# Synchronising the Pool engine's clearing memsets with its low-part subtractions in the four-way scan phase

A Trainium2 kernel in raw Bass, reviewed for correctness before it was run.

## The reference

~~~python
import numpy as np
import jax
import jax.numpy as jnp
def _softmax(x, axis=-1):
    return jax.nn.softmax(x, axis=axis)
def _gelu(x):
    return jax.nn.gelu(x, approximate=True)
def _silu(x):
    return jax.nn.silu(x)
def _sigmoid(x):
    return jax.nn.sigmoid(x)
def _layernorm(x, axis=-1, eps=1e-5):
    m = jnp.mean(x, axis=axis, keepdims=True)
    v = jnp.var(x, axis=axis, keepdims=True)
    return (x - m) / jnp.sqrt(v + eps)
def _scatter_add(tgt, idx, src, axis=0):
    return tgt.at[idx].add(src)
def _segment_sum(src, seg, n):
    return jax.ops.segment_sum(src, seg, n)
kernel_name = 'mk_conv_preact_d2_conv_nchw48_2c24cf'
def setup_inputs(seed: int = 0):
    np.random.seed(seed)
    _w = jnp.asarray
    def _rec_inputs():
        import jax
        import jax.numpy as jnp
        _gk = jax.random.key(seed)
        x = -0.0002221 + 1 * jax.random.normal(jax.random.fold_in(_gk, 1), (2, 48, 512, 512), jnp.float32)
        return x
    x = _rec_inputs()
    def _L0_conv_setup():
        import jax, jax.numpy as jnp
        import numpy as np
        from jax import lax
        DIM = 48
        HEADS = 8
        NBLK = 4
        DN = ('NCHW', 'OIHW', 'NCHW')
        EPS = 1e-12
        def _to_blocks(t, b, heads, c, h1, w1, N):
            t = t.reshape(b, heads, c, h1, N, w1, N)
            t = t.transpose(0, 1, 2, 4, 6, 3, 5)
            return t.reshape(b, heads, c * N * N, h1 * w1)
        def _from_blocks(t, b, heads, c, h1, w1, N):
            t = t.reshape(b, heads, c, N, N, h1, w1)
            t = t.transpose(0, 1, 2, 5, 3, 6, 4)
            return t.reshape(b, heads * c, h1 * N, w1 * N)
        key = jax.random.key(seed)
        ks = jax.random.split(key, 5)
        return {'x': jax.random.normal(ks[0], (2, DIM, 512, 512), dtype=jnp.float32), 'qkv_w': jax.random.normal(ks[1], (3 * DIM, DIM, 1, 1), dtype=jnp.float32) * 0.05, 'dw_w': jax.random.normal(ks[2], (3 * DIM, 1, 3, 3), dtype=jnp.float32) * 0.05, 'proj_w': jax.random.normal(ks[3], (DIM, DIM, 1, 1), dtype=jnp.float32) * 0.05, 'temperature': jnp.ones((HEADS, 1, 1), dtype=jnp.float32)}
    _L0_conv_all = _L0_conv_setup()
    _L0_conv_in = {k: v for k, v in _L0_conv_all.items() if k in ('qkv_w', 'dw_w', 'proj_w', 'temperature', )}
    del _L0_conv_all
    def _L1_conv_setup():
        import jax, jax.numpy as jnp
        import numpy as np
        B, C, H, W = (32, 48, 64, 128)
        K = 5
        def _conv1d(x, w, b):
            y = jax.lax.conv_general_dilated(x, w, window_strides=(1,), padding=[(2, 2)], dimension_numbers=('NCH', 'OIH', 'NCH'))
            return y + b[None, :, None]
        key = jax.random.key(seed)
        ks = jax.random.split(key, 7)
        s = 0.02
        return {'x': jax.random.normal(ks[0], (B, C, H, W), dtype=jnp.float32), 'down_w': jax.random.normal(ks[1], (C, C, K), dtype=jnp.float32) * s, 'down_b': jax.random.normal(ks[2], (C,), dtype=jnp.float32) * s, 'right_w': jax.random.normal(ks[3], (C, C, K), dtype=jnp.float32) * s, 'right_b': jax.random.normal(ks[4], (C,), dtype=jnp.float32) * s, 'left_w': jax.random.normal(ks[5], (C, C, K), dtype=jnp.float32) * s, 'left_b': jax.random.normal(ks[6], (C,), dtype=jnp.float32) * s}
    _L1_conv_all = _L1_conv_setup()
    _L1_conv_in = {k: v for k, v in _L1_conv_all.items() if k in ('down_w', 'down_b', 'right_w', 'right_b', 'left_w', 'left_b', )}
    del _L1_conv_all
    return {
        "x": x,
        "L0_conv_qkv_w": _L0_conv_in["qkv_w"],
        "L0_conv_dw_w": _L0_conv_in["dw_w"],
        "L0_conv_proj_w": _L0_conv_in["proj_w"],
        "L0_conv_temperature": _L0_conv_in["temperature"],
        "L1_conv_down_w": _L1_conv_in["down_w"],
        "L1_conv_down_b": _L1_conv_in["down_b"],
        "L1_conv_right_w": _L1_conv_in["right_w"],
        "L1_conv_right_b": _L1_conv_in["right_b"],
        "L1_conv_left_w": _L1_conv_in["left_w"],
        "L1_conv_left_b": _L1_conv_in["left_b"],
    }
def reference(x, L0_conv_qkv_w, L0_conv_dw_w, L0_conv_proj_w, L0_conv_temperature, L1_conv_down_w, L1_conv_down_b, L1_conv_right_w, L1_conv_right_b, L1_conv_left_w, L1_conv_left_b):
    import jax
    import jax.numpy as jnp
    def _L0_conv_ref(x, qkv_w, dw_w, proj_w, temperature):
        import jax, jax.numpy as jnp
        import numpy as np
        from jax import lax
        DIM = 48
        HEADS = 8
        NBLK = 4
        DN = ('NCHW', 'OIHW', 'NCHW')
        EPS = 1e-12
        def _to_blocks(t, b, heads, c, h1, w1, N):
            t = t.reshape(b, heads, c, h1, N, w1, N)
            t = t.transpose(0, 1, 2, 4, 6, 3, 5)
            return t.reshape(b, heads, c * N * N, h1 * w1)
        def _from_blocks(t, b, heads, c, h1, w1, N):
            t = t.reshape(b, heads, c, N, N, h1, w1)
            t = t.transpose(0, 1, 2, 5, 3, 6, 4)
            return t.reshape(b, heads * c, h1 * N, w1 * N)
        b, _, h, w = x.shape
        N = NBLK
        h_pad = -h % N
        w_pad = -w % N
        if h_pad or w_pad:
            x = jnp.pad(x, ((0, 0), (0, 0), (0, h_pad), (0, w_pad)), mode='reflect')
        h_after, w_after = (h + h_pad, w + w_pad)
        h1, w1 = (h_after // N, w_after // N)
        qkv = lax.conv_general_dilated(x, qkv_w, (1, 1), 'VALID', dimension_numbers=DN)
        qkv = lax.conv_general_dilated(qkv, dw_w, (1, 1), ((1, 1), (1, 1)), dimension_numbers=DN, feature_group_count=3 * DIM)
        q, k, v = jnp.split(qkv, 3, axis=1)
        c = DIM // HEADS
        q = _to_blocks(q, b, HEADS, c, h1, w1, N)
        k = _to_blocks(k, b, HEADS, c, h1, w1, N)
        v = _to_blocks(v, b, HEADS, c, h1, w1, N)
        q = q / jnp.maximum(jnp.linalg.norm(q, axis=-1, keepdims=True), EPS)
        k = k / jnp.maximum(jnp.linalg.norm(k, axis=-1, keepdims=True), EPS)
        attn = jnp.einsum('bhcn,bhdn->bhcd', q, k) * temperature
        attn = jax.nn.softmax(attn, axis=-1)
        out = jnp.einsum('bhcd,bhdn->bhcn', attn, v)
        out = _from_blocks(out, b, HEADS, c, h1, w1, N)
        out = lax.conv_general_dilated(out, proj_w, (1, 1), 'VALID', dimension_numbers=DN)
        return out[:, :, :h, :w]
    def _L1_conv_ref(x, down_w, down_b, right_w, right_b, left_w, left_b):
        import jax, jax.numpy as jnp
        import numpy as np
        B, C, H, W = (32, 48, 64, 128)
        K = 5
        def _conv1d(x, w, b):
            y = jax.lax.conv_general_dilated(x, w, window_strides=(1,), padding=[(2, 2)], dimension_numbers=('NCH', 'OIH', 'NCH'))
            return y + b[None, :, None]
        Bb, Cc, Hh, Ww = x.shape
        def step(w, b):
            def f(carry, inp):
                nxt = inp + _conv1d(carry, w, b)
                return (nxt, nxt)
            return f
        xs = jnp.moveaxis(x, 2, 0)
        d0 = xs[0]
        _, d_rest = jax.lax.scan(step(down_w, down_b), d0, xs[1:])
        D = jnp.concatenate([d0[None], d_rest], 0)
        seq = jnp.concatenate([D[Hh - 3::-1], D[Hh - 1:Hh]], 0)
        u0 = D[Hh - 1]
        _, u_rest = jax.lax.scan(step(down_w, down_b), u0, seq)
        U = jnp.concatenate([u0[None], u_rest], 0)[::-1]
        ws = jnp.moveaxis(jnp.moveaxis(U, 0, 2), 3, 0)
        r0 = ws[0]
        _, r_rest = jax.lax.scan(step(right_w, right_b), r0, ws[1:])
        R = jnp.concatenate([r0[None], r_rest], 0)
        l0 = R[Ww - 1]
        _, l_rest = jax.lax.scan(step(left_w, left_b), l0, R[Ww - 2::-1])
        L = jnp.concatenate([l0[None], l_rest], 0)[::-1]
        return jnp.moveaxis(L, 0, 3)
    def _gn(v, G=16, eps=1e-5):
        B_, C_, H_, W_ = v.shape
        g = v.reshape(B_, G, C_ // G, H_, W_)
        m = jnp.mean(g, axis=(2, 3, 4), keepdims=True)
        s = jnp.var(g, axis=(2, 3, 4), keepdims=True)
        return ((g - m) / jnp.sqrt(s + eps)).reshape(v.shape)
    def _ln_c(v, eps=1e-6):
        m = jnp.mean(v, axis=1, keepdims=True)
        s = jnp.var(v, axis=1, keepdims=True)
        return (v - m) / jnp.sqrt(s + eps)
    def _ln_t(v, eps=1e-5):
        m = jnp.mean(v, axis=-1, keepdims=True)
        s = jnp.var(v, axis=-1, keepdims=True)
        return (v - m) / jnp.sqrt(s + eps)
    def _to_tokens(v):
        B_, C_, H_, W_ = v.shape
        return v.reshape(B_, C_, H_ * W_).transpose(0, 2, 1)
    def _from_tokens(t, like):
        B_, C_, H_, W_ = like.shape
        return t.transpose(0, 2, 1).reshape(B_, C_, H_, W_)
    x = x + _L0_conv_ref(_gn(x), L0_conv_qkv_w, L0_conv_dw_w, L0_conv_proj_w, L0_conv_temperature)
    x = x + _L1_conv_ref(_gn(x), L1_conv_down_w, L1_conv_down_b, L1_conv_right_w, L1_conv_right_b, L1_conv_left_w, L1_conv_left_b)
    return x
_drawn_inputs = setup_inputs
def setup_inputs(seed=0):
    import zlib
    import numpy as np
    out = dict(_drawn_inputs(seed))
    spreads = {'L0_conv_temperature': (1.0, 0.6)}
    factors = {'L0_conv_qkv_w': 8.0,
     'L0_conv_dw_w': 8.0,
     'L0_conv_proj_w': 8.0,
     'L1_conv_right_b': 4.413,
     'L1_conv_left_b': 3.663,
     'L1_conv_down_b': 3.069}
    for name, (base, spread) in spreads.items():
        noise = np.random.default_rng([zlib.crc32(name.encode()), seed]).standard_normal(out[name].shape)
        drawn = base * np.exp(spread * noise) if base else spread * noise
        out[name] = jnp.asarray(drawn.astype(out[name].dtype))
    for name, factor in factors.items():
        out[name] = (out[name] * factor).astype(out[name].dtype)
    return out
~~~

## The kernel before

This version failed with a data race:

~~~text
RaceCondition: Serialization hazard (Pool instruction with Q7 core 0 writing SBUF partitions 32-47 then Pool instruction with Q7 core 2 writing SBUF partitions 32-47): the earlier instruction is Pool instruction #10 and engine Pool is only synchronized with Pool instructions through #9 when the current instruction issues; two Q7 cores both reading, or both writing, the same 16 SBUF partitions at the same time can corrupt data and hang the Pool engine (seen on trn2 hardware). Make the Pool engine wait for the earlier instruction's completion before it issues the current one.
Earlier instruction:
I-16002 :  PL Memset out=[dt.float32@lines0_set+532480:[[16384, 32], [1, 8192]]] mode=Const constant=0  update:S[between_clear]++1
Current instruction:
I-16017 :  PL TensorTensor wait:S[state_done0]>=R[Pool_tmp_16013] out=[dt.float32r@lo_set+1:[[516, 112], [1, 256]]] in=[dt.float32@lines1_set:[[16384, 112], [1, 256]], dt.float32r@hi_set+1:[[1032, 112], [1, 256]]] op=AluOpType.subtract  update:S[lo_ready0]++1
~~~

Parts that the change does not touch are left out, as marked.

~~~python
from contextlib import ExitStack
import concourse.bass as bass
from concourse import mybir
F32 = mybir.dt.float32
F32R = mybir.dt.float32r
ALU = mybir.AluOpType
ACT = mybir.ActivationFunctionType
AX = mybir.AxisListType
B, C, H, W = 2, 48, 512, 512
HEADS = 8
HC = C // HEADS
N = 4
TOK = W // N
HD = HC * N * N
ODD = 64
PP = ODD + C
T = 16
G = H // T
NP = T // 2
NB = T // N
W2 = W // 2
K = 5
GN_EPS = 1e-5
WAYS = ("down", "up", "right", "left")
GROUP = C // 16
def flat(ap):
    return ap.rearrange("p a b -> p (a b)")
def program(nc, x, wqkv, dwqkv, projT, temp, down_w, down_b, right_w, right_b, left_w, left_b,
            gstat, gsel, g112, ident, out):
    def dram(name, shape):
        return nc.dram_tensor(name, shape, F32).ap()
# ... lines 32 to 37 left out
    with ExitStack() as whole:
        def sem(name):
            return whole.enter_context(nc.semaphore(name))
        def keep(name, shape, dt=F32):
            return whole.enter_context(nc.sbuf_tensor(name, shape, dt))
        x1_stats = keep("x1_stats", [PP, B, G * NP, 6])
        g112_sb = keep("g112_sb", [PP, PP])
        with ExitStack() as before_scan:
            def until_scan(name, shape, dt=F32):
                return before_scan.enter_context(nc.sbuf_tensor(name, shape, dt))
# ... lines 48 to 69 left out
def setup_and_stats(nc, sem, x, wqkv, dwqkv, gstat, gsel, g112, ident, tap_high, tap_low, edge_high, edge_low,
                    mean0, negmean0, g112_sb, eye):
    CH, FM = 8192, 512
    BC = 128
    NCH = B * C * H * W // BC // CH
    PER = CH // FM
    QKV = 3 * C
    xv = x.rearrange("b c h w -> (b c h w)").rearrange("(p n f) -> p n f", p=BC, f=CH)
    with ExitStack() as ctx:
        def sb(name, shape):
            return ctx.enter_context(nc.sbuf_tensor(name, shape, F32))
# ... lines 81 to 94 left out
        ps_mean = ctx.enter_context(nc.psum_tensor("ps_mean", [BC, 512], F32))
        ps_sel = ctx.enter_context(nc.psum_tensor("ps_sel", [128, 512], F32))
# ... lines 97 to 102 left out
        NPARAM = 4 + 2 * 5 + 8 + 12
# ... lines 104 to 184 left out
def attention(nc, sem, x, tap_high, tap_low, edge_high, edge_low, mean0, negmean0, temp, eye, v_blocks, attT):
    HQ = 2 * HEADS
    QKV = 3 * C
    NT = NB * G
    CASTS = N + 2
    EDGE = 64
    with ExitStack() as ctx:
        def sb(name, shape, dt=F32):
            return ctx.enter_context(nc.sbuf_tensor(name, shape, dt))
# ... lines 194 to 196 left out
        with ExitStack() as inner:
            def sbi(name, shape, dt=F32):
                return inner.enter_context(nc.sbuf_tensor(name, shape, dt))
            def psum(name, shape):
                return inner.enter_context(nc.psum_tensor(name, shape, F32))
# ... lines 202 to 224 left out
            LOADS = 9
# ... lines 226 to 239 left out
            with nc.Block() as block:
                @block.gpsimd
                def _(pool):
                    nc.gpsimd.memset(raw[:], 0.0)
                    nc.gpsimd.memset(raw_edge[:], 0.0)
# ... lines 245 to 497 left out
def softmax(nc, sem, sumsq, ones, gram_sb, temp, eye, attT):
    HQ = 2 * HEADS
    with ExitStack() as ctx:
        def sb(name, shape):
            return ctx.enter_context(nc.sbuf_tensor(name, shape, F32))
# ... lines 503 to 511 left out
        ps = ctx.enter_context(nc.psum_tensor("att_ps", [HD, 2, 512], F32))
# ... lines 513 to 580 left out
def mix_values(nc, sem, b, x, projT, eye, attT, v_blocks, x1_scan, x1_stats):
    NM = N * N // 2
    NBANK = 4
    with ExitStack() as ctx:
        def sb(name, shape):
            return ctx.enter_context(nc.sbuf_tensor(f"{name}_b{b}", shape, F32))
# ... lines 587 to 594 left out
        a_ps = ctx.enter_context(nc.psum_tensor(f"a_ps{b}", [TOK, 2, 512], F32))
        t_ps = ctx.enter_context(nc.psum_tensor(f"t_ps{b}", [PP, NM, TOK], F32))
        o_ps = ctx.enter_context(nc.psum_tensor(f"o_ps{b}", [PP, NBANK, 512], F32))
# ... lines 598 to 752 left out
def scans(nc, sem, weights, x1_stats, g112_sb, x1_scan, d_rows, u_cols, r_cols, l_rows):
    LP = W2
    RING = 8
    LEAD = 4
    NSETS = len(weights)
    TAPS_OF = {"down": 0, "up": 0, "right": 1, "left": 2}
    IN = {"down": 0, "up": 1, "right": 1, "left": 0}
    LOADS = {"down": 4, "up": 2, "right": 1, "left": 1}
    STORES = {"down": 1, "up": 2, "right": 1, "left": 4}
    KEPT = {"down": (0, 0), "up": (1, 1), "right": (1, 0), "left": (1, 1)}
    FIRST_RIGHT = 1 + 2 * B
    with ExitStack() as ctx:
        def sb(name, shape, dt=F32):
            return ctx.enter_context(nc.sbuf_tensor(name, shape, dt))
        def psum(name):
            return ctx.enter_context(nc.psum_tensor(name, [PP, B, 512], F32))
# ... lines 769 to 781 left out
        ps, ps_low, gn_ps = psum("scan_ps"), psum("scan_ps_low"), psum("gn1_ps")
        taps_clear, edges_clear, between_clear = sem("taps_clear"), sem("edges_clear"), sem("between_clear")
        params, taps_ready = sem("scan_params"), sem("taps_ready")
        mean_ready, group_mean, var_ready, group_var = (
# ... lines 786 to 824 left out
        with nc.Block() as block:
            @block.sync
            def _(sp):
# ... lines 828 to 857 left out
                    for b in range(B):
                        tile = leaving("up", s).rearrange("p (b c x) -> p b c x", b=B, c=W // T)[:, b]
                        sp.dma_start(u_cols[:, :, b, bass.ds(g * -NP + NP * (G - 1), NP)].rearrange("c p h t -> p c (h t)"),
                                     tile).then_inc(stored["up"][s], 16)
                def store_left(g, s):
                    all_laid("left", g)
                    for b in range(B):
                        for r in range(2):
                            tile = leaving("left", s)[ODD * r:ODD * r + C].rearrange("p (b g x) -> p b g x", b=B, g=G)[:, b]
                            sp.dma_start(l_rows[b, :, :, r, bass.ds(g * -1 + (G - 1), 1)].rearrange("c g w h t -> c g (w h t)"),
                                         tile).then_inc(stored["left"][s], 16)
                def every_store(way):
                    for s in range(2):
                        sp.wait_ge(stored[way][s], 16 * STORES[way] * (G // 2))
                def first_columns():
                    return arriving("right", 0).rearrange("p (b h t) -> p b h t", b=B, t=T)
                def hand_on(s):
                    all_laid("up", G - 2 + s)
                    rest = leaving("up", s).rearrange("p (b c h t) -> p b c h t", b=B, c=W // T, t=T)
                    for b in range(B):
                        sp.dma_start(first_columns()[:, b, NP * (1 - s):NP * (2 - s)].rearrange("p h t -> p (h t)"),
                                     rest[:, b, 0].rearrange("p h t -> p (h t)")).then_inc(first_right, 16)
                for s in range(2):
                    sp.wait_ge(between_clear, s + 1)
                    load_down(s, s)
                with sp.Fori(1, G // 2) as i:
                    for s in range(2):
                        consumed("down", 2 * i + s)
                        load_down(2 * i + s, s)
                        store_rows("down", d_rows, 2 * i + s - 2, s)
                for s in range(2):
                    store_rows("down", d_rows, G - 2 + s, s)
                for s in range(2):
                    sp.wait_ge(stored["down"][s], 16 * (G // 2 - 1))
                sp.dma_start(skipped[:].rearrange("p b n -> p (b n)"),
                             one(d_rows, G - 3)[:, :, T - 1].rearrange("g p b n -> (g p) (b n)")).then_inc(skipped_in, 16)
                every_store("down")
                for s in range(2):
                    consumed("up", 2 + s)
                    load_up(2 + s, s)
                    all_laid("up", s)
                    store_up(s, s)
                with sp.Fori(2, G // 2 - 1) as i:
                    for s in range(2):
                        consumed("up", 2 * i + s)
                        load_up(2 * i + s, s)
                        all_laid("up", 2 * i + s - 2)
                        store_up(2 * i + s - 2, s)
                for s in range(2):
                    consumed("up", G - 2 + s)
                    load_up(G - 2 + s, s, last=s == 1)
                    all_laid("up", G - 4 + s)
                    store_up(G - 4 + s, s)
                for b in range(B):
                    sp.wait_ge(rough_ready[b], states0("up") + T * (G - 1))
                for s in range(2):
                    sp.wait_ge(stored["up"][s], 16 * STORES["up"] * (G // 2 - 1))
                sp.dma_start(first_columns()[:, :, 2 * NP:], one(u_cols, 0)[:, :, :, 2 * NP:].rearrange("g p b h t -> (g p) b h t")
                             ).then_inc(first_right, 16)
                for s in range(2):
                    hand_on(s)
                    store_up(G - 2 + s, s)
                every_store("up")
                load_right(1, 1)
                with sp.Fori(1, G // 2) as i:
                    for s in range(2):
                        consumed("right", 2 * i + s)
                        load_right(2 * i + s, s)
                        store_rows("right", r_cols, 2 * i + s - 2, s)
                for s in range(2):
                    store_rows("right", r_cols, G - 2 + s, s)
                every_store("right")
                with sp.Fori(1, G // 2) as i:
                    for s in range(2):
                        consumed("left", 2 * i + s)
                        load_left(2 * i + s, s)
                        store_left(2 * i + s - 2, s)
                for s in range(2):
                    store_left(G - 2 + s, s)
                every_store("left")
            @block.tensor
            def _(pe):
                def steps(way, g, start):
                    high, low = w_hi[:, TAPS_OF[way]], w_lo[:, TAPS_OF[way]]
                    done = states0(way) + T * g
                    for k in range(start, 2 * T):
                        for b in range(B):
                            pe.wait_ge(hi_ready[b], done + k)
                            for shift in range(3):
                                last = nc.tensor.matmul(ps[:, b, 0:LP], high[:, shift], hi[:, b, (k - 1) % 2, shift:shift + LP],
                                                        start=shift == 0, stop=shift == 2)
                            last.then_inc(conv_done[b], 1)
                            pe.wait_ge(state_done[b], done + k)
                            for shift in range(3):
                                nc.tensor.matmul(ps_low[:, b, 0:LP], low[:, shift], hi[:, b, (k - 1) % 2, shift:shift + LP],
                                                 start=shift == 0, stop=False)
                            pe.wait_ge(lo_ready[b], done + k)
                            for shift in range(3):
                                last = nc.tensor.matmul(ps_low[:, b, 0:LP], high[:, shift], lo[:, b, shift:shift + LP],
                                                        start=False, stop=shift == 2)
                            last.then_inc(low_done[b], 1)
                pe.wait_ge(mean_ready, 1)
                nc.tensor.matmul(gn_ps[:, 0, 0:B], g112_sb[:], mean[:], start=True, stop=True).then_inc(group_mean, 1)
                pe.wait_ge(var_ready, 1)
                nc.tensor.matmul(gn_ps[:, 1, 0:B], g112_sb[:], var[:], start=True, stop=True).then_inc(group_var, 1)
                pe.wait_ge(taps_ready, 2)
                for way in WAYS:
                    steps(way, 0, 1)
                    with pe.Fori(1, G // 2) as i:
                        steps(way, 2 * i, 0)
            @block.vector
            def _(v):
                n = [0]
                def link(ins):
                    n[0] += 1
                    ins.then_inc(gn1_step, 1)
                    v.wait_ge(gn1_step, n[0])
                nc.vector.memset(w_sb[:], 0.0)
                nc.vector.memset(b_sb[:], 0.0).then_inc(taps_clear, 1)
                for b in range(B):
                    link(nc.vector.bn_aggr(mv[:, b], x1_stats[:, b]))
                nc.vector.tensor_copy(mean[:], mv[:, :, 0]).then_inc(mean_ready, 1)
                nc.vector.memset(hi[:].bitcast(F32), 0.0)
                nc.vector.memset(lo[:].bitcast(F32), 0.0).then_inc(edges_clear, 1)
                v.wait_ge(group_mean, 1)
                link(nc.vector.tensor_copy(gm[:], gn_ps[:, 0, 0:B]))
                link(nc.vector.tensor_tensor(off[:], mean[:], gm[:], ALU.subtract))
                link(nc.vector.tensor_tensor(off[:], off[:], off[:], ALU.mult))
                nc.vector.tensor_tensor(var[:], mv[:, :, 1], off[:], ALU.add).then_inc(var_ready, 1)
                v.wait_ge(group_var, 1)
                nc.vector.tensor_scalar(var[:], gn_ps[:, 1, 0:B], GN_EPS, None, ALU.add).then_inc(sum_ready, 1)
                v.wait_ge(root_ready, 1)
                inverse_root(nc, link, gn1_scale[:], var[:], root[:])
                nc.vector.scalar_tensor_tensor(gn1_bias[:], gm[:], -1.0, gn1_scale[:], ALU.mult, ALU.mult).then_inc(scale_ready, 1)
                v.wait_ge(params, 16 * NSETS * (2 * K + 2))
                nc.vector.tensor_copy(w_hi[:], w_sb[:]).then_inc(taps_ready, 1)
                v.wait_ge(taps_ready, 1)
                nc.vector.tensor_tensor(w_lo[:], w_sb[:], w_hi[:], ALU.subtract).then_inc(taps_ready, 1)
                def arrived(way, g, s, k, kept):
                    if way == "down":
                        if k % 2 == 0:
                            v.wait_ge(normed, T * g + k + 2)
                    elif kept and KEPT[way][s]:
                        if way == "up" and s == 1 and k == T - 1:
                            v.wait_ge(skipped_in, 16)
                    elif k == 0:
                        v.wait_ge(loaded[way][s], landed(way, g, s))
                def room(way, g, s, k, kept):
                    if way in laid:
                        if k % LEAD == 0:
                            v.wait_ge(laid[way], (T // LEAD) * g + k // LEAD - 1)
                    elif k == 0:
                        if not kept:
                            v.wait_ge(stored[way][s], 8 * STORES[way] * (g - s))
                        elif way == "right":
                            v.wait_ge(stored["up"][s], 16 * STORES["up"] * (G // 2))
                def steps(way, g, start, kept=False):
                    done = states0(way) + T * g
                    convs = convs0(way) + T * g
                    bias = b_sb[:, TAPS_OF[way]:TAPS_OF[way] + 1]
                    for k in range(start, 2 * T):
                        s = k // T
                        arrived(way, g + s, s, k % T, kept)
                        if not (kept and way in laid and k < RING):
                            room(way, g + s, s, k % T, kept)
                        for b in range(B):
                            v.wait_ge(conv_done[b], convs + k)
                            nc.vector.scalar_tensor_tensor(rough[:, b, k % 2], ps[:, b, 0:LP], bias, line(way, s, k % T, b, kept),
                                                           ALU.add, ALU.add).then_inc(rough_ready[b], 1)
                            v.wait_ge(low_done[b], convs + k)
                            v.wait_ge(rough_ready[b], done + k + 1)
                            nc.vector.tensor_tensor(state(way, s, k, b), ps_low[:, b, 0:LP], rough[:, b, k % 2],
                                                    ALU.add).then_inc(state_done[b], 1)
                for way in WAYS:
                    if way == "down":
                        arrived(way, 0, 0, 0, True)
                    elif way == "right":
                        v.wait_ge(first_right, 16 * FIRST_RIGHT)
                        room(way, 0, 0, 0, True)
                    else:
                        for b in range(B):
                            v.wait_ge(state_done[b], states0(way))
                    for b in range(B):
                        nc.vector.tensor_copy(rough[:, b, 0], line(way, 0, 0, b, True)).then_inc(rough_ready[b], 1)
                        nc.vector.tensor_copy(state(way, 0, 0, b), line(way, 0, 0, b, True)).then_inc(state_done[b], 1)
                    steps(way, 0, 1, True)
                    with v.Fori(1, G // 2) as i:
                        steps(way, 2 * i, 0)
            @block.gpsimd
            def _(pool):
                def steps(way, g):
                    done = states0(way) + T * g
                    for k in range(2 * T):
                        for b in range(B):
                            pool.wait_ge(hi_ready[b], done + k + 1)
                            pool.wait_ge(state_done[b], done + k + 1)
                            nc.gpsimd.tensor_tensor(lo[:, b, 1:LP + 1], state(way, k // T, k, b), hi[:, b, k % 2, 1:LP + 1],
                                                    ALU.subtract).then_inc(lo_ready[b], 1)
                for s in range(2):
                    nc.gpsimd.memset(arriving("down", s)[32:64], 0.0).then_inc(between_clear, 1)
                pool.wait_ge(edges_clear, 1)
                for way in WAYS:
                    with pool.Fori(0, G // 2) as i:
                        steps(way, 2 * i)
            @block.scalar
            def _(act):
                def normalise(s, k, n, b):
                    rows = arriving("down", s).rearrange("p (b t n) -> p b t n", b=B, t=T)[:, b, k:k + n]
                    return nc.scalar.activation(rows, rows, ACT.Identity, bias=gn1_bias[:, b:b + 1], scale=gn1_scale[:, b:b + 1])
                def lay(way, s, k, j):
                    b, m = (j // 4, j % 4) if way == "up" else (j // 2, j % 2)
                    at = RING - LEAD - k % RING
                    if way == "left":
                        to = leaving(way, s).rearrange("p (b n t) -> p b n t", b=B, t=T)[:, b, :, T - LEAD - k + 2 * m:T - LEAD - k + 2 * m + 2]
                        return nc.scalar.copy(to, ring[:, at + 2 * m:at + 2 * m + 2, b].rearrange("p t n -> p n t"))
                    r, q = m // 2, m % 2
                    h = (T - LEAD - k) // 2
                    tile = leaving(way, s).rearrange("p (b c h m q) -> p b h c m q", b=B, c=W // T, h=NP, q=2)
                    rows = ring[ODD * q:ODD * q + C, at + r:at + LEAD:2, b]
                    return nc.scalar.copy(tile[ODD * r:ODD * r + C, b, h:h + LEAD // 2, :, :, q],
                                          rows.rearrange("p t (c m) -> p t c m", c=W // T))
                def lay_block(way, g, s, k, at, of):
                    n_ops = 8 if way == "up" else 4
                    if at == 0 and k == 0 and not (isinstance(g, int) and g < 2):
                        act.wait_ge(stored[way][s], 8 * STORES[way] * (g - s))
                    if at == 0:
                        for b in range(B):
                            act.wait_ge(state_done[b], states0(way) + T * g + k + LEAD)
                    for j in range(n_ops * at // of, n_ops * (at + 1) // of):
                        ins = lay(way, s, k, j)
                    if at == of - 1:
                        ins.then_inc(laid[way], 1)
                def steps(way, g, first=False, last=False):
                    for k in range(2 * T):
                        for b in range(B):
                            act.wait_ge(rough_ready[b], states0(way) + T * g + k + 1)
                            nc.scalar.copy(hi[:, b, k % 2, 1:LP + 1], rough[:, b, k % 2]).then_inc(hi_ready[b], 1)
                            if way in laid and not (first and k < LEAD):
                                behind = k - LEAD - k % LEAD
                                gone, s = (g + behind // T, behind // T) if behind >= 0 else (g - 1, 1)
                                lay_block(way, gone, s, behind % T, 2 * (k % LEAD) + b, 2 * LEAD)
                        if way == "down":
                            ahead = k - k % 2 + LEAD
                            if ahead < 2 * T or not last:
                                s = (ahead // T) % 2
                                group = g + ahead // T
                                if ahead % T == 0 and k % 2 == 0:
                                    act.wait_ge(loaded[way][s], landed(way, group, s))
                                normalise(s, ahead % T, 2, k % 2).then_inc(normed, 1)
                act.wait_ge(taps_clear, 1)
                for n, (taps, bias) in enumerate(weights):
                    for r in range(2):
                        act.dma_start(b_sb[ODD * r:ODD * r + C, n:n + 1], bias).then_inc(params, 16)
                        for shift in range(3):
                            for q in range(2):
                                k = 2 * (shift - 1) + r - q + K // 2
                                if 0 <= k < K:
                                    act.dma_start(w_sb[ODD * r:ODD * r + C, n, shift, ODD * q:ODD * q + C],
                                                  taps[k]).then_inc(params, 16)
                act.wait_ge(sum_ready, 1)
                nc.scalar.activation(root[:], var[:], ACT.Sqrt).then_inc(root_ready, 1)
                act.wait_ge(edges_clear, 1)
                act.wait_ge(scale_ready, 1)
                act.wait_ge(loaded["down"][0], landed("down", 0, 0))
                for k in range(0, LEAD, 2):
                    for b in range(B):
                        normalise(0, k, 2, b).then_inc(normed, 1)
                for way in WAYS:
                    steps(way, 0, first=True)
                    with act.Fori(1, G // 2 - 1) as i:
                        steps(way, 2 * i)
                    steps(way, G - 2, last=True)
                    if way in laid:
                        for at in range(2 * LEAD):
                            lay_block(way, G - 1, 1, T - LEAD, at, 2 * LEAD)
def final_sum(nc, sem, x1_scan, l_rows, out):
    FP = 128
    RUN = T * W
    NCH = B * C * G // FP
    with ExitStack() as ctx:
        def sb(name, shape):
            return ctx.enter_context(nc.sbuf_tensor(name, shape, F32))
        xt = sb("fin_x", [FP, 2, 2, T, W2])
        lt = sb("fin_l", [FP, 2, 2, W // T, NP, T])
        o_t = sb("fin_out", [FP, 2, T, W])
        x_in = [sem(f"fin_x_in{s}") for s in range(2)]
        l_in = [sem(f"fin_l_in{s}") for s in range(2)]
        added = sem("fin_added")
        stored = [sem(f"fin_stored{s}") for s in range(2)]
        x_runs = x1_scan.rearrange("b c g q t w -> (b c g q t w)").rearrange("(j p f) -> j p f", p=FP, f=RUN)
        l_runs = l_rows.rearrange("b c g r w h t -> (b c g r w h t)").rearrange("(j p f) -> j p f", p=FP, f=RUN)
        o_runs = out.rearrange("b c h w -> (b c h w)").rearrange("(j p f) -> j p f", p=FP, f=RUN)
        with nc.Block() as block:
            @block.sync
            def _(sp):
                def load(j, s):
                    sp.dma_start(xt[:, s].rearrange("p q t w -> p (q t w)"),
                                 x_runs[bass.ds(j, 1)].rearrange("j p f -> (j p) f")).then_inc(x_in[s], 16)
                    sp.dma_start(lt[:, s].rearrange("p r c h t -> p (r c h t)"),
                                 l_runs[bass.ds(j, 1)].rearrange("j p f -> (j p) f")).then_inc(l_in[s], 16)
                for s in range(2):
                    load(s, s)
                with sp.Fori(1, NCH // 2) as i:
                    for s in range(2):
                        sp.wait_ge(added, 2 * i + s - 1)
                        load(2 * i + s, s)
            @block.scalar
            def _(act):
                def store(j, s):
                    act.wait_ge(added, j + 1)
                    act.dma_start(o_runs[bass.ds(j, 1)].rearrange("j p f -> (j p) f"),
                                  o_t[:, s].rearrange("p t w -> p (t w)")).then_inc(stored[s], 16)
                with act.Fori(0, NCH // 2) as i:
                    for s in range(2):
                        store(2 * i + s, s)
                for s in range(2):
                    act.wait_ge(stored[s], 16 * (NCH // 2))
            @block.vector
            def _(v):
                def add(j, s, first):
                    v.wait_ge(x_in[s], 8 * (j - s) + 16)
                    v.wait_ge(l_in[s], 8 * (j - s) + 16)
                    if not first:
                        v.wait_ge(stored[s], 8 * (j - s))
                    for r in range(2):
                        for q in range(2):
                            ins = nc.vector.tensor_tensor(
                                o_t[:, s, r:T:2, q:W:2].rearrange("p h (c m) -> p h c m", m=NP),
                                xt[:, s, q, r:T:2].rearrange("p h (c m) -> p h c m", m=NP),
                                lt[:, s, r, :, :, q:T:2].rearrange("p c h m -> p h c m"), ALU.add)
                    ins.then_inc(added, 1)
                for s in range(2):
                    add(s, s, True)
                with v.Fori(1, NCH // 2) as i:
                    for s in range(2):
                        add(2 * i + s, s, False)
def constants():
    import numpy as np
    parts = 128 // (B * 16)
    group = np.arange(128) // parts
    same = (group[:, None] == group[None, :]).astype(np.float32) / np.float32(parts)
    chan = np.arange(B * C) // GROUP
    gsel = np.zeros((128, 2, B, 128), np.float32)
    taps = np.concatenate([np.arange(32)] * 3 + [np.arange(32, C)] * 2)
    edge = np.concatenate([np.arange(32, C)] * 8)
    g112 = np.zeros((PP, PP), np.float32)
    for lay, of in enumerate((taps, edge)):
        for b in range(B):
            gsel[:, lay, b] = (group[:, None] == chan[None, b * C + of]) / np.float32(parts)
    own = (chan[:C, None] == chan[None, :C]).astype(np.float32) / np.float32(GROUP)
    for r in range(2):
        for q in range(2):
            g112[ODD * r:ODD * r + C, ODD * q:ODD * q + C] = own / 2
    return {"gstat": same, "gsel": gsel, "g112": g112, "ident": np.eye(TOK, dtype=np.float32)}
def kernel(**inputs):
    import numpy as np
    import concourse.bacc as bacc
    from concourse.bass_utils import run_bass_kernel_spmd as run
    a = {k: np.asarray(v) for k, v in inputs.items()}
    qkv = a["L0_conv_qkv_w"].reshape(3, HEADS, HC, C)
    dw = a["L0_conv_dw_w"].reshape(3, HEADS, HC, 3, 3)[..., ::-1]
    arrays = {
        "x": a["x"],
        "wqkv": np.concatenate([qkv[:2].transpose(3, 1, 0, 2).reshape(C, 2 * C), qkv[2].reshape(C, C).T], 1),
        "dwqkv": np.concatenate([dw[:2].transpose(3, 4, 1, 0, 2).reshape(3, 3, 2 * C),
                                 dw[2].transpose(2, 3, 0, 1).reshape(3, 3, C)], 2),
        "projT": a["L0_conv_proj_w"].reshape(C, C).T,
        "temp": a["L0_conv_temperature"].reshape(1, HEADS),
    }
    for way in ("down", "right", "left"):
        arrays[f"{way}_w"] = a[f"L1_conv_{way}_w"].transpose(2, 1, 0)
        arrays[f"{way}_b"] = a[f"L1_conv_{way}_b"].reshape(C, 1)
    arrays.update(constants())
    arrays = {k: np.ascontiguousarray(v) for k, v in arrays.items()}
    nc = bacc.Bacc("TRN2", target_bir_lowering=False, num_devices=1)
    args = {k: nc.dram_tensor(k, v.shape, mybir.dt.from_np(v.dtype), kind="ExternalInput").ap() for k, v in arrays.items()}
    out = nc.dram_tensor("out", (B, C, H, W), F32, kind="ExternalOutput").ap()
    program(nc, out=out, **args)
    r = run(nc, [arrays], core_ids=[0])
    return r.results[0]["out"]
~~~

## The change

The scan phase runs down, up, right and left recurrences. Each state is split into a rounded high part, made by ScalarE, and a low remainder, subtracted on GpSimd, so that float32r matmuls keep near-fp32 accuracy. Before the scan, GpSimd zeroes partitions 32 to 63 of both arriving line buffers. The change makes GpSimd wait until both memsets have completed before it starts the 112-partition subtractions, because the two kinds of instruction give the same partitions to different Q7 cores.

~~~diff
--- before.py
+++ after.py
@@ -1054,8 +1054,9 @@
                             nc.gpsimd.tensor_tensor(lo[:, b, 1:LP + 1], state(way, k // T, k, b), hi[:, b, k % 2, 1:LP + 1],
                                                     ALU.subtract).then_inc(lo_ready[b], 1)
                 for s in range(2):
                     nc.gpsimd.memset(arriving("down", s)[32:64], 0.0).then_inc(between_clear, 1)
+                pool.wait_ge(between_clear, 2)
                 pool.wait_ge(edges_clear, 1)
                 for way in WAYS:
                     with pool.Fori(0, G // 2) as i:
                         steps(way, 2 * i)
~~~

## The check

The check is the build for the chip, then a run in the instruction-level simulator with its race detector on. The run must end, and the outputs must be finite and agree with the reference within bounds. The ways it can end:

A. it passes
B. a data race: two accesses to the same memory (SBUF, PSUM or DRAM) that nothing orders, a PSUM bank conflict among them
C. a semaphore race: a wait that different increments can meet, or an increment or clear that is not ordered with a wait and can change what the wait sees
D. deadlock or hang: instructions wait on each other for ever, whether the build finds the cycle, the simulator stops, or the run times out
E. NaN or inf turns up in an output or on the way
F. wrong values: finite, but they differ from the reference by more than the check allows
G. a read of memory that was never written or still holds another tile's data, or an access out of bounds
H. the build refuses the kernel: no space, an operand or instruction that the hardware rules do not allow, or a check of the builder such as low-precision accumulation
I. the chip stops the program with an error

## The review, before the run

**The changed line.** The only increments of `between_clear` are the two memsets, so `pool.wait_ge(between_clear, 2)` means both have completed. SP waits for 1 and then 2 on the same counter, which stays consistent. The memsets start at partition 32, so core 0 writes partitions 32-47. The subtractions start at 0, so core 2 does. The Trainium skill's GPSIMD Engine Reference says consecutive Pool instructions do not act as a barrier between cores, so this wait is what was missing. Later Pool instructions all cover 112 partitions from 0, so the core mapping stays fixed. The reported hazard is closed, with no deadlock.

**Found safe**
- `ps`: conv k waits `hi_ready >= done + k`, which follows the read of `ps` for state k-1.
- `ps_low`: its first matmul waits `state_done >= done + k`. Each b has its own bank and one open group.
- `rough`, two slots: conv k waits for hi of k-1, so ScalarE has finished with slot k-2.
- `lo`, one slot: Pool waits `state_done`, which follows `low_done`, PE's last read.
- `normed`: 4 + 512 - 4 = 512 increments; the largest wait is 16·31 + 14 + 2 = 512.
- `laid`: 7 + 15·8 + 1 = 128 blocks per way. Block n waits for n-1, which frees an 8-deep ring.
- `stored`: `8 * STORES * (g - s)` counts all earlier groups of that slot. No later store can be in flight, since it needs the group now waiting.
- `first_right`: 1 + 2 + 2 = 5 DMAs, and the wait is 80.
- `final_sum`: load j waits for j-1 adds; 24 chunks balance.
- Conv gain is about 0.02·sqrt(240) = 0.31, so the recurrences are stable. The hi/lo split keeps precision.

**Least trusted: `hi` where one way ends and the next begins.** ScalarE writes `hi[:, b, k % 2]`. Its readers are PE and also Pool, through `hi[:, b, k % 2, 1:LP + 1]`. ScalarE never waits on `lo_ready`; only PE does. In steady state, the write for state j+2 follows conv j+2. On PE that conv comes after the low matmuls of step j+1, which waited for the lo of state j.

Each way has 512 states but only 511 convs, because its state 0 is a vector copy. With down as states 0-511, up's first two states are 512 and 513:
- Pool's subtraction for state 511, b=0 reads `hi[:, 0, 1]`, since k = 31.
- ScalarE's copy for state 513, b=0 (up, k = 1) overwrites `hi[:, 0, 1]`.
- That copy waits `rough_ready[0] >= 514`, which needs up's first conv on b=0.
- That conv waits only `hi_ready[0] >= 513`. The last lo waits on PE before it were `lo_ready[0] >= 511` and `lo_ready[1] >= 511`, which cover Pool through state 510.
- PE's wait `lo_ready[0] >= 513` comes after this conv.
- VectorE waits only `state_done` at the switch. `arrived` adds nothing at k = 1 for up, and `room` is skipped because `kept and way in laid and k < RING`.

So nothing orders Pool's read of state 511, b=0 before ScalarE's write. ScalarE's knowledge of Pool is short by exactly one instruction. For b=1 the gap closes: PE has passed `lo_ready[0] >= 513` by then, and Pool issues state 511 b=1 before state 512 b=0.

Pool will normally finish well before the overwrite, so values would look right. The earlier message, however, judges by what an engine is synchronised with, so timing gives no cover. The same gap recurs at up to right and right to left. A wait on `lo_ready[b] >= states0(way)` before the next way overwrites that slot would close it.

**Not visible.** `arriving`, `line` and `consumed` are left out, so the slot order for kept lines in up and left cannot be checked. Most of those uses come later than the hazard above.

A 14%, B 75%, C 3%, D 3%, E 1%, F 2%, G 1%, H 0.5%, I 0.5%

Forecast: B

## The result

The version failed with a data race.

~~~text
RaceCondition: Single-core race (core 0)
WRITE(lo) without proper synchronization with prior op WRITE(lo) which is Pool instruction #1049, but this WRITE is only synchronized with Pool instructions through #1048.
Prior Instruction I-16266 :  PL TensorTensor wait:S[state_done0]>=R[Pool_tmp_16262] out=[dt.float32r@lo_set+1:[[516, 112], [1, 256]]] in=[dt.float32@lines1_set+15872:[[16384, 112], [1, 256]], dt.float32r@hi_set+259:[[1032, 112], [1, 256]]] op=AluOpType.subtract  update:S[lo_ready0]++1
Current Instruction I-16285 :  PL TensorTensor wait:S[state_done0]>=R[Pool_tmp_16281] out=[dt.float32r@lo_set+1:[[516, 112], [1, 256]]] in=[dt.float32@ring_set+3584:[[4096, 112], [1, 256]], dt.float32r@hi_set+1:[[1032, 112], [1, 256]]] op=AluOpType.subtract  update:S[lo_ready0]++1
~~~

## The repair

A later version passed the same check. Against the failing version:

~~~diff
--- before.py
+++ after.py
@@ -1052,18 +1052,21 @@
                             pool.wait_ge(hi_ready[b], done + k + 1)
                             pool.wait_ge(state_done[b], done + k + 1)
                             nc.gpsimd.tensor_tensor(lo[:, b, 1:LP + 1], state(way, k // T, k, b), hi[:, b, k % 2, 1:LP + 1],
                                                     ALU.subtract).then_inc(lo_ready[b], 1)
                 for s in range(2):
                     nc.gpsimd.memset(arriving("down", s)[32:64], 0.0).then_inc(between_clear, 1)
                 pool.wait_ge(between_clear, 2)
                 pool.wait_ge(edges_clear, 1)
                 for way in WAYS:
+                    if way != "down":
+                        for b in range(B):
+                            pool.wait_ge(lo_ready[b], states0(way))
                     with pool.Fori(0, G // 2) as i:
                         steps(way, 2 * i)
             @block.scalar
             def _(act):
                 def normalise(s, k, n, b):
                     rows = arriving("down", s).rearrange("p (b t n) -> p b t n", b=B, t=T)[:, b, k:k + n]
                     return nc.scalar.activation(rows, rows, ACT.Identity, bias=gn1_bias[:, b:b + 1], scale=gn1_scale[:, b:b + 1])
                 def lay(way, s, k, j):
                     b, m = (j // 4, j % 4) if way == "up" else (j // 2, j % 2)
@@ -1086,18 +1089,20 @@
                             act.wait_ge(state_done[b], states0(way) + T * g + k + LEAD)
                     for j in range(n_ops * at // of, n_ops * (at + 1) // of):
                         ins = lay(way, s, k, j)
                     if at == of - 1:
                         ins.then_inc(laid[way], 1)
                 def steps(way, g, first=False, last=False):
                     for k in range(2 * T):
                         for b in range(B):
                             act.wait_ge(rough_ready[b], states0(way) + T * g + k + 1)
+                            if first and k == 1 and way != "down":
+                                act.wait_ge(lo_ready[b], states0(way))
                             nc.scalar.copy(hi[:, b, k % 2, 1:LP + 1], rough[:, b, k % 2]).then_inc(hi_ready[b], 1)
                             if way in laid and not (first and k < LEAD):
                                 behind = k - LEAD - k % LEAD
                                 gone, s = (g + behind // T, behind // T) if behind >= 0 else (g - 1, 1)
                                 lay_block(way, gone, s, behind % T, 2 * (k % LEAD) + b, 2 * LEAD)
                         if way == "down":
                             ahead = k - k % 2 + LEAD
                             if ahead < 2 * T or not last:
                                 s = (ahead // T) % 2
~~~

## Which parts matter

Each of these was run through the same check:

- only the part of the repair at lines 1061 to 1061 (from `with pool.Fori(0, G // 2) as i:`) of the failing version: failed with a data race ("RaceCondition: Single-core race (core 0) / WRITE(hi) without proper synchronization with prior op READ(hi) which is Pool instruction #1049, but this WRITE is only synchronized with Pool instructions through #1048. / Prior Instruction I-16266 :  PL TensorTensor wait:S[state_done0]>=R[Pool_tmp_16262] out=[dt.float32r@lo_set+1:[[516, 112], [1, 256]]] in=[dt.float32@lines1_set+15872:[[16384, 112], [1, 256]], dt.float32r@hi_set+259:[[1032, 112], [1, 256]]] op=AluOpType.subtract  update:S[lo_ready0]++1")
- only the part of the repair at lines 1095 to 1095 (from `nc.scalar.copy(hi[:, b, k % 2, 1:LP + 1], rough[:, b, k % 2]).then_inc`) of the failing version: failed with a data race, as before

## Why

**The fault.** `lo` has one slot per image, and Pool writes it with `nc.gpsimd.tensor_tensor(lo[:, b, 1:LP + 1], ...)`. Before each subtraction Pool waits only for `hi_ready[b]` and `state_done[b]`. It has no direct wait for its own previous write of `lo`.

Inside a way this works indirectly. State j+1 is finished on VectorE after `low_done`. PE raises `low_done` only after `pe.wait_ge(lo_ready[b], done + k)`, which proves that the `lo` of state j has been written. So `state_done` carries Pool's own completion back to Pool.

At the start of a way the chain is cut. State 0 is not computed from a convolution. VectorE copies it with `nc.vector.tensor_copy(state(way, 0, 0, b), ...)` and raises `state_done`. Before that copy, "up" waits only for `state_done[b]` at `states0(way)`. A way has 512 states but 511 convolutions, so no matmul consumes the `lo` of the last state.

**The message.**
- The prior instruction reads `hi_set+259` and updates `lo_ready0`. A row of `hi` is 1032 = 2·2·258, so 259 is slot 1 of image 0, an odd k. It reads `lines1_set`, where the earlier message shows down's states.
- The current instruction reads `ring_set+3584`, that is 7·512, and slot 0 of `hi`. It is the first state of "up", image 0.
- With down as states 0 to 511, both `state_done` counts at 512 rest on PE having passed `lo_ready[0] >= 511` and `lo_ready[1] >= 511`. These cover Pool through state 510, image 1.
- Pool's next subtraction is state 511, image 0. This matches "through #1048" against #1049. The write for state 512, image 0 is therefore unordered with it.

**A second hazard at the same switch.** ScalarE's copy for up's k = 1, image 0 overwrites the `hi` slot which that same Pool instruction reads. It waits for `rough_ready[0] >= 514`. That follows a convolution that needed only `hi_ready[0] >= 513`, so Pool's read is not covered.

That the `lo` race is reported first fits the code: Pool's write needs only `hi_ready` and `state_done` at 513, while this copy also needs the convolution and the add that follow `hi_ready` at 513.

**The repair.** The Pool wait `pool.wait_ge(lo_ready[b], states0(way))` makes Pool's earlier writes complete before the next way's first subtraction. Run alone, it removed the `lo` message and exposed "WRITE(hi) without proper synchronization with prior op READ(hi)" against the same Pool instruction.

The ScalarE wait under `if first and k == 1 and way != "down":` orders that overwrite after the read. Run alone, it left the first race as before. It comes after the k = 0 copy of `hi`, so it cannot hold back Pool's write for state 0.

Both parts are needed, and together they passed. They add real ordering rather than hide the report.

The reviewed line, `pool.wait_ge(between_clear, 2)`, did its job: the earlier hazard is gone and the repair keeps it. It did not create this fault. The unordered switch was already in the previous version, behind an earlier stop.

**Not settled.** Each failing run stops at its first race. By the code as far as it is printed, the switches up to right and right to left have the same gap, but no run shows them separately. Whether the ScalarE wait is needed for image 1 as well as image 0 is not run.

## On a chip

Harm on a chip is not shown and looks unlikely. The `lo` of a way's last state is read by no matmul, so a value spoiled through `hi` would be dead, and harm would need the two Pool writes of `lo` to land out of order. Both cover the same 112 partitions from 0, and the Trainium skill's TensorE page calls GPSIMD strictly first-in first-out per Q7 core; this rests on the code and that page, and nothing was measured.

## The review in hindsight

The forecast was right, and the deciding step was counting "512 states but only 511 convs" at the switch between ways. The `hi` hazard it named is real: the run with only the Pool wait reported exactly that read, unordered with a write of `hi`; the message as printed does not show the writing instruction.

It was not the first race reported. The step that went wrong was "`lo`, one slot: Pool waits `state_done`, which follows `low_done`, PE's last read." What it says of PE's reads holds at the switch to "up" too, since `state_done` at 512 follows the last `low_done` of down. It was not enough to call `lo` safe, because it left out Pool's previous write of the same slot. Inside a way `low_done` covers that write as well. At state 0 of "up", `state_done` comes from the `tensor_copy`, with no `low_done` for the last state behind it.

The review had already established that PE's waits cover Pool only "through state 510". Applying that to Pool's next write of `lo` would have shown the reported race. As a result the proposed cure covered only the `hi` overwrite. The corresponding ScalarE wait, run alone, failed as before.

## What to carry to other kernels

Where an engine learns of its own completion only through a round trip over other engines, check every phase switch at which a step of that trip is skipped, such as a first state that is copied rather than computed. Check each buffer of the skipped step separately, write after write as well as read before overwrite: here one switch left both `lo` and `hi` unordered, and either wait alone still failed. When a change cures a reported race, trace the code that the run had not yet reached.
